# A change to a kernel

A Trainium2 kernel in raw Bass. Each change is traced through the code before it is run; then its result is given, and at the end why.

## The inputs

From the reference program:

~~~python
kernel_name = 'mk_decoder_preln_d2_seqx_r4_00baa5'
~~~

The reference program's inputs, by name, type and shape:

~~~text
x: float32 [2, 1024, 256]
ctx_768: float32 [2, 154, 192]
L0_attn_w_q: float32 [16, 16]
L0_attn_b_q: float32 [16, 16]
L0_attn_phi_q: float32 [16, 16]
L0_attn_w_k: float32 [16, 16]
L0_attn_b_k: float32 [16, 16]
L0_attn_phi_k: float32 [16, 16]
L0_attn_w_v: float32 [16, 16]
L0_attn_b_v: float32 [16, 16]
L0_attn_w_out: float32 [256]
L0_attn_b_out: float32 [256]
L0_xattn_ln1_g: float32 [256]
L0_xattn_ln1_b: float32 [256]
L0_xattn_ln2_g: float32 [192]
L0_xattn_ln2_b: float32 [192]
L0_xattn_Wq: float32 [256, 256]
L0_xattn_bq: float32 [256]
L0_xattn_Wk: float32 [192, 256]
L0_xattn_bk: float32 [256]
L0_xattn_Wv: float32 [192, 256]
L0_xattn_bv: float32 [256]
L0_xattn_Wo: float32 [256, 256]
L0_xattn_bo: float32 [256]
L0_ffn_gate_weight: float32 [8, 256]
L0_ffn_e_score_correction_bias: float32 [8]
L0_ffn_gate_proj: float32 [8, 128, 256]
L0_ffn_up_proj: float32 [8, 128, 256]
L0_ffn_down_proj: float32 [8, 256, 128]
L1_attn_q_w: float32 [256, 256]
L1_attn_q_b: float32 [256]
L1_attn_k_w: float32 [256, 256]
L1_attn_k_b: float32 [256]
L1_attn_v_w: float32 [256, 512]
L1_attn_v_b: float32 [512]
L1_attn_g_w: float32 [256, 512]
L1_attn_g_b: float32 [512]
L1_attn_o_w: float32 [512, 256]
L1_attn_o_b: float32 [256]
L1_xattn_Wq: float32 [256, 512]
L1_xattn_Wk: float32 [192, 512]
L1_xattn_Wv: float32 [192, 512]
L1_xattn_Wo: float32 [512, 256]
L1_xattn_bo: float32 [256]
L1_ffn_k0: bool [512, 1024]
L1_ffn_k1: bool [1024, 1024]
L1_ffn_k2: bool [1024, 256]
L1_ffn_s0: float32 []
L1_ffn_s1: float32 []
L1_ffn_s2: float32 []
~~~

## The kernel

This version passes the check below. Parts that the changes do not touch are left out, as marked.

~~~python
from contextlib import ExitStack
import itertools
import math
import numpy as np
import concourse.bass as bass
from concourse import mybir
from concourse.alu_op_type import AluOpType as ALU
ACT = mybir.ActivationFunctionType
F32 = mybir.dt.float32
F16 = mybir.dt.float16
BF16 = mybir.dt.bfloat16
U8 = mybir.dt.uint8
U32 = mybir.dt.uint32
AX_X = mybir.AxisListType.X
P = 128
B, S, D = 2, 1024, 256
NT = B * S // P
TB = S // P
# ... lines 19 to 47 left out
class Tally:
    def __init__(self, eng, sem):
        self.eng, self.sem, self.base, self.seen = eng, sem, 0, 0
    def mark(self, ins):
        ins.then_inc(self.sem, 1)
        self.seen += 1
# ... lines 54 to 57 left out
        self.before = self.base + self.seen
# ... lines 59 to 66 left out
RING = 24
ROOT2 = math.sqrt(2.0)
QUADS, SLOTS, EXPS = 8, 9, 12
RING = 24
ROOT2 = math.sqrt(2.0)
QUADS, SLOTS, EXPS = 8, 9, 12
RING = 24
# ... lines 74 to 76 left out
RING = 24
# ... lines 78 to 80 left out
RING = 24
ROOT2 = math.sqrt(2.0)
PER_RADIAN = TABLE / (2 * math.pi)
def table_attention(nc, x, ins, early, signals):
    with ExitStack() as ctx:
        sb = lambda n, s, d=F32: ctx.enter_context(nc.sbuf_tensor(f"t_{n}", s, d))
        sem = lambda n: signals.new(f"t_{n}")
# ... lines 88 to 101 left out
        of = sb("of", [P, 2, TB, P], F16)
# ... lines 103 to 112 left out
        quarter, half = sb("quarter", [P, 1]), sb("half", [P, 1])
# ... lines 114 to 116 left out
        s_par, s_row, s_const = sem("s_par"), sem("s_row"), sem("s_const")
        s_x = [sem(f"s_x{k}") for k in range(4)]
        s_v, s_g = sem("s_v"), sem("s_g")
        nm_ready, var_ready, mean_ready, rs_ready, xn_ready = sem("nm_ready"), sem("var_ready"), sem("mean_ready"), sem("rs_ready"), sem("xn_ready")
# ... lines 121 to 124 left out
        first, moved = sem("first"), [sem(f"moved{k}") for k in range(3)]
# ... lines 126 to 164 left out
        def _(sp):
            for j, n in enumerate(("w_q", "b_q", "phi_q", "w_k", "b_k", "phi_k")):
                sp.dma_start(params[j:j + 1, :], ins["L0_attn_" + n].rearrange("h d -> (h d)").unsqueeze(0)).then_inc(s_par, 16)
            for j, n in enumerate(("w_v", "b_v")):
                sp.dma_start(rows[:, j, :], ins["L0_attn_" + n].rearrange("h d -> (h d)").partition_broadcast(P)).then_inc(s_row, 16)
            for j, n in enumerate(("w_out", "b_out")):
                sp.dma_start(rows[:, 2 + j, :], ins["L0_attn_" + n].partition_broadcast(P)).then_inc(s_row, 16)
            early.load(sp, ins)
            def move(g, c, lo, hi, done):
                for dst, src in moves(g, c, lo, hi):
                    sp.dma_start(dst, src).then_inc(done, 16)
# ... lines 176 to 191 left out
        def _(g):
# ... lines 193 to 199 left out
            g.memset(half[:], 0.5).then_inc(s_const, 1)
# ... lines 201 to 204 left out
            def inverse_root(b):
                g.wait_ge(var_ready, b + 1)
                g.tensor_tensor(sm[:, 4, TB * b:TB * b + TB], sm[:, 3, TB * b:TB * b + TB], sm[:, 5, 0:TB], ALU.pow).then_inc(rs_ready, 1)
# ... lines 208 to 222 left out
        def _(v):
# ... lines 224 to 227 left out
            def sums(b, h, t0, t1):
                v.wait_ge(s_x[2 * b + h], 16)
                for t in range(TB * b + t0, TB * b + t1):
                    own.mark(v.bn_stats(st[:, t, :], x[:, t, :]))
            def variances(b):
                tiles = slice(TB * b, TB * b + TB)
# ... lines 234 to 240 left out
                v.scalar_tensor_tensor(s3, s1, 1.0 / D, s0, ALU.mult, ALU.add).then_inc(var_ready, 1)
                L(v.tensor_tensor(s2, me, mo, ALU.add))
                v.tensor_scalar(s2, s2, 0.5, None, ALU.mult).then_inc(mean_ready, 1)
            def offsets(b):
                tiles = slice(TB * b, TB * b + TB)
                v.wait_ge(rs_ready, b + 1)
                v.wait_ge(mean_ready, b + 1)
                v.scalar_tensor_tensor(sm[:, 0, tiles], sm[:, 2, tiles], -1.0, sm[:, 4, tiles], ALU.mult, ALU.mult).then_inc(nm_ready, 1)
            def normalise(t0, t1, done):
                for t in range(t0, t1):
                    v.tensor_scalar(xn[:, t], x[:, t, :], sm[:, 2, t:t + 1], sm[:, 4, t:t + 1],
                                    ALU.subtract, ALU.mult).then_inc(done, 1)
            def gains(dst, w):
                L(v.scalar_tensor_tensor(dst, w, -1.0, w, ALU.mult, ALU.max))
                L(v.tensor_scalar(dst, dst, 1.0, None, ALU.add))
                L(v.reciprocal(dst, dst))
            def row_gains(k, w, b, c):
                gains(rrow[:, k, c], rows[:, w, c])
                own.mark(v.tensor_scalar(rrow[:, k, c], rrow[:, k, c], PER_RADIAN, None, ALU.mult))
# ... lines 260 to 273 left out
            def angles(n, h=None):
                lo, hi = (0, S) if h is None else (512 * h, 512 * h + 512)
                v.wait_ge(stepped, AT[("turn", n, h)] + 1)
                for k in range(2):
                    ak = sines[:, S * k + lo:S * k + hi]
                    own.mark(v.scalar_tensor_tensor(ak, trow[:, lo:hi], cols[:, n % 2, 3 * k + 2:3 * k + 3], ak, ALU.mult, ALU.add))
# ... lines 280 to 304 left out
            def parts_free(n):
                for g in (2 * n - 2, 2 * n - 1):
                    v.wait_ge(moved[g % 3], moves_of(g))
                if n == 1:
                    v.wait_ge(first, 16 * 8)
            def pre_v(n):
                b, c = n // 2, slice(128 * (n % 2), 128 * (n % 2) + 128)
                by_head = lambda row: row[:, c].rearrange("p (h d) -> p h d", d=DH).unsqueeze(2).broadcast_to((P, 8, TB, DH))
                a4 = va[:].rearrange("p (h t d) -> p h t d", h=8, d=DH)
                rows_ = xn[:, TB * b:TB * b + TB, c].rearrange("p t (h d) -> p h t d", d=DH)
# ... lines 315 to 317 left out
                if n == 2:
                    v.wait_ge(xn_next, TB)
# ... lines 320 to 326 left out
            def post_v(n):
                b, heads = n // 2, slice(8 * (n % 2), 8 * (n % 2) + 8)
# ... lines 329 to 337 left out
            def front_o(g, j):
                v.wait_ge(ot_turned, 2 * g + j + 1)
                sums = ot[j][:].rearrange("p (t h d) -> p t h d", t=4, h=4)
                dst = ou[:, g // 2 % 2, 4 * j:4 * j + 4, 64 * (g % 2):64 * (g % 2) + 64].rearrange("p t (h d) -> p t h d", d=DH)
# ... lines 342 to 344 left out
                v.tensor_tensor(dst, sums[:, :, :, 0:DH], rec[:].unsqueeze(3).broadcast_to((P, 4, 4, DH)), ALU.mult).then_inc(ot_free, 1)
            def place_of(n):
                if n < 3:
                    return TB * (n // 2), TB, 128 * (n % 2), 128
                if n == 3:
                    return TB, TB, 128, 64
                return TB + 4 * (n - 4), 4, 192, 64
            def pre_o(n):
                t0, tiles, c0, wide = place_of(n)
                a, f, t_ = part_of(ou, n), part_of(of, n), part_of(tmp[:].rearrange("p (u t d) -> p u t d", u=1, d=P).broadcast_to((P, 2, TB, P)), n)
# ... lines 355 to 370 left out
            sums(0, 1, 4, TB)
# ... lines 372 to 380 left out
            own.mark(v.tensor_scalar(recs[:], recs[:], PER_RADIAN, None, ALU.mult))
            own.mark(v.tensor_scalar(by_k[:, :, :, 1], by_k[:, :, :, 1], PER_RADIAN, None, ALU.mult))
# ... lines 383 to 385 left out
            sums(1, 1, 4, TB)
# ... lines 387 to 399 left out
            v.wait_ge(s_row, 16 * 4)
            row_gains(0, 0, 1, slice(0, 128))
# ... lines 402 to 418 left out
            row_gains(0, 0, 1, slice(128, D))
            pre_v(1)
            row_gains(1, 2, 3, slice(0, D))
            v.wait_ge(rs_ready, 2)
            v.wait_ge(mean_ready, 2)
            normalise(TB, 2 * TB, xn_next)
# ... lines 425 to 460 left out
        def _(a):
            for b in range(B):
                for h in range(2):
                    t0 = TB * b + 4 * h
# ... lines 465 to 487 left out
            def waves(pre, n, done, w):
                a.wait_ge(pre, n)
                a.activation(w, w, ACT.Sin, scale=SIN_SCALE).then_inc(done, 1)
# ... lines 491 to 503 left out
            def move_sines(h):
                a.wait_ge(bent, 2 * pieces_of(0, h))
                for dst, src in moves(0, 1, 512 * h, 512 * h + 512):
                    a.dma_start(dst, src).then_inc(moved[0] if h else first, 16)
            a.wait_ge(nm_ready, 1)
            for t in range(4, TB):
# ... lines 510 to 512 left out
            for h in range(2):
# ... lines 514 to 517 left out
                a.activation(piece(frac), piece(frac), ACT.Square, bias=half[:]).then_inc(squared, 1)
# ... lines 519 to 544 left out
        def _(t):
# ... lines 546 to 550 left out
            def turn_step(n, h=None):
# ... lines 552 to 555 left out
                for i in range(TB) if h is None else range(4 * h, 4 * h + 4):
                    if n == 0:
                        t.wait_ge(xn_late if i >= 4 else xn_ready, i % 4 + 1)
                    if n == 2 and i == 0:
                        t.wait_ge(xn_next, TB)
                    last = t.transpose(sc[s % 2][:, P * i:P * i + P], xn[:, TB * b + i, P * c:P * c + P], ident[:])
                last.then_inc(filled, 1)
            def exp_step(e):
                s = AT[("exp", e, None)]
                g = e // EXPS
                if e == 0:
                    t.wait_ge(recs_ready, 1)
                    t.wait_ge(first, 16 * 8)
# ... lines 569 to 573 left out
                for part, (of_k, of_q) in itertools.product(range(2), ((0, 0), (0, 1), (1, 0))):
                    for slot, h, k in chunks:
                        pieces = PIECES[slot % SLOTS]
                        if part < len(pieces):
                            j, i, at, w = pieces[part]
                            r = slice(32 * h, 32 * h + 32)
# ... lines 580 to 644 left out
class Rows:
    RING = 4
    def __init__(self, nc, ctx, signals, name, x, room):
        sb = lambda n, s, d=F32: ctx.enter_context(nc.sbuf_tensor(f"{name}_{n}", s, d))
        sem = lambda n: signals.new(f"{name}_{n}")
# ... lines 650 to 655 left out
        self.first = room[:, 1536:2560].bitcast(F16).rearrange("p (c n) -> p c n", c=4)
        self.alternate = False
        self.s_c, self.var_ready, self.rs_ready, self.nm_ready, self.xh_ready, self.xn_ready, self.turned, self.xT_ready = (
            sem(n) for n in ("s_c", "var_ready", "rs_ready", "nm_ready", "xh_ready", "xn_ready", "turned", "xT_ready"))
    def adopt(self, later, alternate=False):
        self.later, self.alternate = later, alternate
    def block(self, b):
        if self.alternate:
            return self.later if b % 2 else self.first
        return self.first if b == 0 else self.later[:, :, BT * (b - 1):BT * b]
# ... lines 666 to 668 left out
    def span(self, b):
        n = BT // P
        return slice(n * b, n * b + n)
    def constants(self, g):
        g.memset(self.sm[:, 4, :], -0.5).then_inc(self.s_c, 1)
    def power(self, g, b):
        t = self.span(b)
        g.wait_ge(self.s_c, 1)
        g.wait_ge(self.var_ready, b + 1)
        g.tensor_tensor(self.sm[:, 3, t], self.sm[:, 2, t], self.sm[:, 4, t], ALU.pow).then_inc(self.rs_ready, 1)
# ... lines 679 to 682 left out
    def statistics(self, v, own, t0, t1):
        for k in range(t0, t1):
            own.mark(v.bn_stats(self.st[:, k, :], self.x[:, k, :]))
    def spread(self, v, own, b):
        t, sm, L = self.span(b), self.sm, own.link
# ... lines 688 to 693 left out
        v.scalar_tensor_tensor(sm[:, 2, t], sm[:, 1, t], 1.0 / D, sm[:, 0, t], ALU.mult, ALU.add).then_inc(self.var_ready, 1)
        v.wait_ge(self.var_ready, b + 1)
        L(v.tensor_tensor(sm[:, 1, t], me, mo, ALU.add))
        L(v.tensor_scalar(sm[:, 1, t], sm[:, 1, t], 0.5, None, ALU.mult))
    def offsets(self, v, b):
        t, sm = self.span(b), self.sm
        v.wait_ge(self.rs_ready, b + 1)
# ... lines 701 to 707 left out
    def low(self, v, own, n):
        for t in (2 * n, 2 * n + 1):
            wait(v, self.xn_ready, t - 1)
            own.mark(v.tensor_scalar(self.xn[:, t % 2, :], self.x[:, t, :], self.sm[:, 1, t:t + 1], self.sm[:, 3, t:t + 1], ALU.subtract, ALU.mult))
# ... lines 712 to 726 left out
class Opening:
    SPANS, FIRST = ((0, 4), (4, 10), (10, NT)), 2
    def __init__(self, signals, x, room):
        sem = lambda n: signals.new(f"op_{n}")
        self.x = x
        self.xn = room[:, 0:512].rearrange("p (t d) -> p t d", t=2)
        self.xT = room[:, 512:1024].bitcast(F16).rearrange("p (t c k) -> p t c k", t=2, c=4)
# ... lines 734 to 736 left out
        self.made, self.var_ready, self.rs_ready, self.nm_ready, self.normed, self.x_turned, self.x_high, self.x_split = (
            sem(n) for n in ("made", "var_ready", "rs_ready", "nm_ready", "normed", "x_turned", "x_high", "x_split"))
# ... lines 739 to 744 left out
    def power(self, g, n):
        t, sm = slice(*self.SPANS[n]), self.sm
        g.wait_ge(self.var_ready, n + 1)
        g.tensor_tensor(sm[:, 3, t], sm[:, 2, t], sm[:, 5, t], ALU.pow).then_inc(self.rs_ready, 1)
    def statistic(self, v, own, t):
        own.mark(v.bn_stats(self.st[:, t, :], self.x[:, t, :]))
# ... lines 751 to 753 left out
    def spread(self, v, own, n):
        t, sm, L = slice(*self.SPANS[n]), self.sm, own.link
# ... lines 756 to 761 left out
        v.scalar_tensor_tensor(sm[:, 2, t], sm[:, 1, t], 1.0 / D, sm[:, 0, t], ALU.mult, ALU.add).then_inc(self.var_ready, 1)
        L(v.tensor_tensor(sm[:, 4, t], me, mo, ALU.add))
    def offsets(self, v, n):
        t, sm = slice(*self.SPANS[n]), self.sm
        v.wait_ge(self.rs_ready, n + 1)
# ... lines 767 to 779 left out
    def high(self, a, t, ps):
        a.wait_ge(self.x_turned, t + 1)
        a.copy(self.xT[:, t % 2, 0:2, :], ps[:, 0:D].rearrange("p (c k) -> p c k", c=2)).then_inc(self.x_high, 1)
    def low(self, v, t, ps):
        v.wait_ge(self.x_high, t + 1)
        v.tensor_tensor(self.xT[:, t % 2, 2:4, :], ps[:, 0:D].rearrange("p (c k) -> p c k", c=2), self.xT[:, t % 2, 0:2, :], ALU.subtract).then_inc(self.x_split, 1)
    def project(self, t_, t, keys, psq):
# ... lines 787 to 789 left out
        for ec in range(4):
            for c in range(2):
                for px, pw in ((0, 0), (0, 1), (1, 0)):
                    last = t_.matmul(psq[:, P * ec:P * ec + P], keys.wq16[:, pw, c, P * ec:P * ec + P], self.xT[:, t % 2, 2 * px + c, :],
                                     start=(ec + c + px + pw == 0), stop=(c + px == 2), skip_group_check=True)
        last.then_inc(self.q_ready, 1)
    def copy_q(self, a, t, psq):
        a.wait_ge(self.q_ready, t + 1)
        a.mul(self.qT[:, t % 2].rearrange("p c k -> p (c k)"), psq[:], QSCALE).then_inc(self.q_copied, 1)
class Early:
# ... lines 800 to 807 left out
    def load(self, sp, ins):
        pre = "L0_xattn_"
        for dst, src, s in ((self.cT, ins["ctxT"], self.s_ctx), (self.wk, ins[pre + "Wk"], self.s_w), (self.wv, ins[pre + "Wv"], self.s_w)):
            sp.dma_start(dst[:, 0, :], src[0:P]).then_inc(s, 16)
            sp.dma_start(dst[0:CK - P, 1, :], src[P:CK]).then_inc(s, 16)
        for dst, nm in ((self.wqT, "WqT"), (self.wo, "Wo")):
            sp.dma_start(dst, ins[pre + nm].rearrange("(c p) d -> p c d", p=P)).then_inc(self.s_w, 16)
        col = lambda nm: ins[pre + nm].rearrange("(c p) -> p c", p=P)
        for j, nm in enumerate(("bk", "bv", "bq")):
            sp.dma_start(self.bias[:, j, :], col(nm), allow_slow_non_contiguous=True).then_inc(self.s_vec, 16)
        for j, nm in enumerate(("ln1_g", "ln1_b")):
            sp.dma_start(self.gain[:, :, j], col(nm), allow_slow_non_contiguous=True).then_inc(self.s_vec, 16)
        for j, nm in enumerate(("ln2_g", "ln2_b")):
            v_ = ins[pre + nm]
# ... lines 822 to 827 left out
class Keys:
# ... lines 829 to 835 left out
        sem = lambda n: signals.new(f"ck_{n}")
# ... lines 837 to 841 left out
        self.in_high, self.in_split, self.made, self.bo_hi, self.bo_ready = (sem(n) for n in ("in_high", "in_split", "made", "bo_hi", "bo_ready"))
        self.prod, self.high_set, self.k_used, self.used, self.padded = (sem(n) for n in ("prod", "high_set", "k_used", "used", "padded"))
    def borrow(self, ahead, cT, psum):
        full = ahead.xT.bitcast(F32)[:]
# ... lines 846 to 861 left out
    def load(self, sp, ins):
        pre = "L1_xattn_"
        for dst, nm, s in ((self.wk, "Wk", self.s_wk), (self.wv, "Wv", self.s_wv)):
            sp.dma_start(dst[:, 0, :], ins[pre + nm][0:P]).then_inc(s, 16)
            sp.dma_start(dst[0:CK - P, 1, :], ins[pre + nm][P:CK]).then_inc(s, 16)
# ... lines 867 to 915 left out
    def bias_high(self, a):
        a.wait_ge(self.s_bo, 2 * 16)
        a.wait_ge(self.made, 5)
        r = slice(self.LO_ROW, self.LO_ROW + 1)
        a.mul(self.bo_high[r], self.bo[r], WGAIN).then_inc(self.bo_hi, 1)
        a.mul(self.bo16[0:1], self.bo[0:1], WGAIN).then_inc(self.bo_hi, 1)
    def bias_low(self, v):
        r = slice(self.LO_ROW, self.LO_ROW + 1)
# ... lines 924 to 939 left out
    def step_product(self, t_, i):
# ... lines 941 to 958 left out
        elif kind == "vo":
            b, h = c
            r = slice(64 * (h % 2), 64 * (h % 2) + 64)
# ... lines 962 to 976 left out
def single_attention(nc, x, ins, lent, keys, ahead, early, routes, signals):
    SCALE = E1 ** -0.5
    PAIRS, RINGS = NT // 2, 4
# ... lines 980 to 983 left out
    with ExitStack() as ctx:
        sb = lambda n, s, d=F32: ctx.enter_context(nc.sbuf_tensor(f"c0_{n}", s, d))
        sem = lambda n: signals.new(f"c0_{n}")
# ... lines 987 to 1001 left out
        xn, xT = sb("xn", [P, 4, D]), sb("xT", [P, RINGS, 4, 2 * P], F16)
# ... lines 1003 to 1006 left out
        spare = xT[:, 2:4].rearrange("p a b n -> p (a b n)")
# ... lines 1008 to 1012 left out
        made, s_v, s_g = sem("made"), sem("s_v"), sem("s_g")
        var_ready, rs_ready, nm_ready, normed, x_turned, x_high, x_split = (
            sem(n) for n in ("var_ready", "rs_ready", "nm_ready", "normed", "x_turned", "x_high", "x_split"))
# ... lines 1016 to 1032 left out
        KV = [(kfull, k16, 0, c) for c in range(2)] + [(vfull, v16, 1, c) for c in range(2)]
# ... lines 1034 to 1060 left out
        def _(g):
            own = Tally(g, s_g)
            def power(n):
                t = slice(*SPANS[n])
                g.wait_ge(var_ready, n + 1)
                g.tensor_tensor(sm[:, 3, t], sm[:, 2, t], sm[:, 5, t], ALU.pow).then_inc(rs_ready, 1)
# ... lines 1067 to 1091 left out
        def _(v):
            own = Tally(v, s_v)
            L = own.link
            def statistics(n):
                for t in range(*SPANS[n]):
                    own.mark(v.bn_stats(st[:, t, :], x[:, t, :]))
            def spread(stat, s, n, again, done):
# ... lines 1099 to 1105 left out
                v.scalar_tensor_tensor(s[:, 2], s[:, 1], grow / n, s[:, 0], ALU.mult, ALU.add).then_inc(done, 1)
                L(v.tensor_tensor(s[:, 4], me, mo, ALU.add))
            def x_spread(n):
                t = slice(*SPANS[n])
                spread(st[:, t], sm[:, :, t], D, True, var_ready)
            def offsets(n):
                t = slice(*SPANS[n])
                v.wait_ge(rs_ready, n + 1)
# ... lines 1114 to 1133 left out
            def x_low(p):
                if inside(p):
                    v.wait_ge(x_high, p + 1)
                    v.tensor_tensor(xT[:, p % RINGS, 2:4, :], psx[:].rearrange("p (c k) -> p c k", c=2), xT[:, p % RINGS, 0:2, :], ALU.subtract).then_inc(x_split, 1)
# ... lines 1138 to 1171 left out
            for k in range(3):
                src, n = tokens(k)
                v.wait_ge(c_turned, 1 + k // 2)
                own.mark(v.bn_stats(cst[0:n, k, :], src))
# ... lines 1176 to 1196 left out
            own.mark(v.tensor_tensor(qb[:, :, 0], extra[:, 500:502], early.bias[:, 2, :], ALU.add))
# ... lines 1198 to 1206 left out
            r = slice(LO, LO + 1)
# ... lines 1208 to 1247 left out
        def _(a):
# ... lines 1249 to 1257 left out
            def high_x(p):
                if inside(p):
                    a.wait_ge(x_turned, p + 1)
                    wait(a, scored, p - RINGS + 1)
                    a.copy(xT[:, p % RINGS, 0:2, :], psx[:].rearrange("p (c k) -> p c k", c=2)).then_inc(x_high, 1)
            def kv(n):
                dst, parts, j, c = KV[n]
# ... lines 1265 to 1267 left out
                a.activation(dst[:, c, :], KV_BANK[n], ACT.Identity, bias=add_, scale=1.0 / WGAIN).then_inc(kv_high, 1)
# ... lines 1269 to 1305 left out
            for dst in (c16[0:r, 0, 1, :], full[0:r, 1, :]):
                last = a.activation(dst, back(1), ACT.Identity, bias=early.c_gain[0:r, 1, 1:2], scale=early.c_gain[0:r, 1, 0:1])
# ... lines 1308 to 1320 left out
            r = slice(LO, LO + 1)
# ... lines 1322 to 1356 left out
        def _(t_):
# ... lines 1358 to 1383 left out
            def score(p):
                if inside(p):
# ... lines 1386 to 1388 left out
                    for i in range(2):
                        d = pss[:, q, CTX * i:CTX * i + CTX]
                        for c in range(2):
                            for px, pw in THREE:
                                mm(d, xT[:, r, 2 * px + c, P * i:P * i + P], A[:, pw, c, b, :], start=(i + c + px + pw == 0), stop=False, skip_group_check=True)
# ... lines 1394 to 1492 left out
def headed_attention(nc, x, ins, keys, signs, rows, opening, signals):
# ... lines 1494 to 1497 left out
    RING, LAST = 5, NT - 1
# ... lines 1499 to 1501 left out
    with ExitStack() as ctx:
        sb = lambda n, s, d=F32: ctx.enter_context(nc.sbuf_tensor(f"c1_{n}", s, d))
        sem = lambda n: signals.new(f"c1_{n}")
# ... lines 1505 to 1511 left out
        psx, psq, pss, pso = ps("psx", [P, 512]), ps("psq", [P, 512]), ps("pss", [P, RING, 512]), ps("pso", [P, 512])
# ... lines 1513 to 1520 left out
        ROW_BANKS = (psx.bitcast(F16)[:, 512:1024], psq.bitcast(F16)[:, 0:512])
# ... lines 1522 to 1526 left out
        def turned(t, j):
            return (pso, psq, pso)[j][:] if t == 0 else pss[:, (3, 4, 0)[j]]
# ... lines 1529 to 1661 left out
        def _(a):
# ... lines 1663 to 1669 left out
            def copy_q(t):
                if inside(t) and t >= opening.FIRST:
                    wait(a, scored, 2 * (t - 1))
                    wait(a, two_scored, t - 1)
                    opening.copy_q(a, t, psq)
# ... lines 1675 to 1719 left out
        def _(t_):
# ... lines 1721 to 1725 left out
            def project(t):
                if inside(t) and t >= opening.FIRST:
                    if t == 3:
                        t_.wait_ge(p_split, 2)
                    opening.project(t_, t, keys, psq)
            def score(t):
                if inside(t):
                    b, q = t // TB, t % 2
                    t_.wait_ge(q_copied, t + 1)
                    for n, h in enumerate(ORDER):
# ... lines 1736 to 1740 left out
                        r = slice(64 * (h % 2), 64 * (h % 2) + 64)
# ... lines 1742 to 1759 left out
            def output(t):
                if inside(t):
                    b, q = t // TB, t % 2
# ... lines 1763 to 1794 left out
class Lent:
# ... lines 1796 to 1802 left out
        self.limit, self.after = sb("limit", [P, NE]), sb("after", [P, NE, NE])
        self.cwT, self.pick = sb("cwT", [P, B * S], F16), sb("pick", [P, NE, P], F16)
        self.made = signals.new("gw_made")
# ... lines 1806 to 1815 left out
        own.link(g.affine_select(out=self.pick[:], in_=self.pick[:], compare_op=ALU.not_equal, fill=1.0 / WSCALE, base=0,
                                 pattern=[[-1, NE], [0, P]], channel_multiplier=1))
        g.affine_select(out=self.pick[:], in_=self.pick[:], compare_op=ALU.not_equal, fill=1.0 / WSCALE, base=-NE,
                        pattern=[[-1, NE], [0, P]], channel_multiplier=1).then_inc(self.made, 1)
    def load(self, sp, ins, which):
        for j in which:
            n = ("gateT", "upT", "downT")[j]
            if j < 2:
                dst, src = self.raw[:, j, :].rearrange("p (c k) -> p c k", c=2), ins[n].rearrange("(c p) e i -> p c (e i)", p=P)
            else:
                dst, src = self.raw[:, 2, :], ins[n].rearrange("i e d -> i (e d)")
            sp.dma_start(dst, src).then_inc(self.landed[j], 16)
    def piece(self, n):
        c = slice(1024 * (n % 2), 1024 * (n % 2) + 1024)
# ... lines 1830 to 1839 left out
class Routes(Rows):
# ... lines 1841 to 1843 left out
        sem = lambda n: signals.new(f"mr_{n}")
# ... lines 1845 to 1888 left out
    def among(self, v, own, vals, n, top, lent):
        TPB, L = BT // P, own.link
# ... lines 1891 to 1895 left out
        own.mark(v.tensor_reduce(top, above, AX_X, ALU.add))
# ... lines 1897 to 1900 left out
        TPB, L = BT // P, own.link
# ... lines 1902 to 1910 left out
        t, L = self.span(b), own.link
# ... lines 1912 to 1920 left out
def experts(nc, x, ins, lent, ahead, routes, signals):
    with ExitStack() as ctx:
        sb = lambda n, s, d=F32: ctx.enter_context(nc.sbuf_tensor(f"m_{n}", s, d))
        sem = lambda n: signals.new(f"m_{n}")
        ps = lambda n, s, d=F32: ctx.enter_context(nc.psum_tensor(f"m_{n}", s, d))
        TPB = BT // P
        routes.adopt(sb("xT", [P, 4, BT * (NBLK - 1)], F16))
# ... lines 1928 to 1941 left out
        s_v, s_g, made = sem("s_v"), sem("s_g"), sem("made")
# ... lines 1943 to 2104 left out
HR, KD, VD = 16, 16, 32
# ... lines 2106 to 2109 left out
def tables():
    f = np.float32
    half = (f(1.0) / np.power(f(10000.0), np.linspace(0.0, 1.0, KD // 2, dtype=f))).astype(f)
    angle = np.repeat(half, 2)
# ... lines 2114 to 2120 left out
    cos, sin = np.cos(turn)[:, None, :], (np.sin(turn) * sign)[:, None, :]
    lay = lambda a: np.ascontiguousarray(a.reshape(TB, P, -1).transpose(1, 0, 2).astype(f))
    rcos = lay(np.stack([cos * q_gain, cos * k_gain], 1))
    rsin = lay(np.stack([sin * q_gain, sin * k_gain], 1))
# ... lines 2125 to 2128 left out
    return {"ret_cos": rcos, "ret_sin": rsin, "ret_floor": floor, "ret_keep": keep}
class Ahead:
    SPANS = ((0, 4), (4, 12), (12, NT))
    NB = 1536 + D
    LO_ROW = 32
    def __init__(self, nc, ctx, signals, x):
        sb = lambda n, s, d=F32: ctx.enter_context(nc.sbuf_tensor(f"ra_{n}", s, d))
        sem = lambda n: signals.new(f"ra_{n}")
        self.x = x
        self.st, self.sm = sb("st", [P, NT, 6]), sb("sm", [P, 5, NT])
        self.xn = sb("xn", [P, 2, D])
        self.xT = sb("xT", [P, 4, B * S], F16)
        self.ident = sb("ident", [P, P])
        self.w16, self.wo16 = sb("w16", [P, 2, 2, 1536], F16), sb("wo16", [P, 2, 4, D], F16)
        self.bhi, self.b16 = sb("bhi", [P, self.NB], F16), sb("b16", [P, self.NB], F16)
        self.one16 = sb("one16", [P, P], F16)
        self.mean = sb("mean", [P, 2 * HR])
        self.tab0 = sb("tab0", [P, 2, 512])
        self.made, self.var_ready, self.rs_ready = sem("made"), sem("var_ready"), sem("rs_ready")
        self.normed, self.turned, self.nm_ready = sem("normed"), sem("turned"), sem("nm_ready")
        self.high_done, self.ready = sem("high_done"), sem("ready")
# ... lines 2150 to 2162 stand in the diff
        self.last = room[:, 4096:4096 + 1536]
        self.brow = room[:, 5632:5632 + D]
    def load(self, sp, ins):
        sp.dma_start(self.rawo, ins["L1_attn_o_w"].rearrange("(c p) n -> p c n", p=P)).then_inc(self.s_o, 16)
        n = 0
        for nm, w in (("q", 256), ("k", 256), ("v", 512), ("g", 512)):
            sp.dma_start(self.raw[:, :, n:n + w], ins[f"L1_attn_{nm}_w"].rearrange("(c p) n -> p c n", p=P)).then_inc(self.s_w, 16)
            sp.dma_start(self.last[:, n:n + w], ins[f"L1_attn_{nm}_w"][D - 1:D].broadcast_to((P, w))).then_inc(self.s_last, 16)
            n += w
        for row in (0, self.LO_ROW):
            sp.dma_start(self.brow[row:row + 1], ins["L1_attn_o_b"].unsqueeze(0)).then_inc(self.s_b, 16)
        n = 0
        sp.wait_ge(self.s_w, 4 * 16)
        for nm, w in (("q", 256), ("k", 256), ("v", 512), ("g", 512)):
            sp.dma_start(self.raw[P - 1:P, 1, n:n + w], ins[f"L1_attn_{nm}_b"].unsqueeze(0)).then_inc(self.s_row, 16)
# ... lines 2178 to 2183 stand in the diff
        own.link(g.memset(self.sm[:, 4, :], -0.5))
        own.link(g.memset(self.xn[:, :, D - 1:D], 1.0))
        own.link(g.memset(self.ident[:], 0.0))
        g.affine_select(out=self.ident[:], in_=self.ident[:], compare_op=ALU.not_equal, fill=1.0, base=0,
                        pattern=[[-1, P]], channel_multiplier=1).then_inc(self.made, 1)
    def fold(self, g, j):
        c = slice(512 * j, 512 * j + 512)
        g.wait_ge(self.s_w, 4 * 16)
        g.wait_ge(self.s_last, 4 * 16)
        g.tensor_tensor(self.raw[:, 0, c], self.raw[:, 0, c], self.last[:, c], ALU.subtract).then_inc(self.folded, 1)
        g.tensor_tensor(self.raw[0:P - 1, 1, c], self.raw[0:P - 1, 1, c], self.last[0:P - 1, c], ALU.subtract).then_inc(self.folded, 1)
    def power(self, g, n):
        t = slice(*self.SPANS[n])
        g.wait_ge(self.var_ready, n + 1)
        g.tensor_tensor(self.sm[:, 3, t], self.sm[:, 2, t], self.sm[:, 4, t], ALU.pow).then_inc(self.rs_ready, 1)
    def statistics(self, v, own, k0, k1):
        for t in range(k0, k1):
            own.mark(v.bn_stats(self.st[:, t, :], self.x[:, t, :]))
    def spread(self, v, own, n):
        t = slice(*self.SPANS[n])
        sm, L = self.sm, own.link
# ... lines 2205 to 2210 left out
        v.scalar_tensor_tensor(sm[:, 2, t], sm[:, 1, t], 1.0 / D, sm[:, 0, t], ALU.mult, ALU.add).then_inc(self.var_ready, 1)
        v.wait_ge(self.var_ready, n + 1)
        L(v.tensor_tensor(sm[:, 1, t], me, mo, ALU.add))
        L(v.tensor_scalar(sm[:, 1, t], sm[:, 1, t], 0.5, None, ALU.mult))
    def center(self, v, t):
        v.wait_ge(self.rs_ready, 1 + sum(t >= a for a, _ in self.SPANS[1:]))
# ... lines 2217 to 2219 left out
    def offsets(self, v, n):
        t = slice(*self.SPANS[n])
        v.wait_ge(self.rs_ready, n + 1)
# ... lines 2223 to 2234 left out
    def high(self, a, t, ps):
        a.wait_ge(self.turned, t + 1)
        a.copy(self.xT[:, 0:2, P * t:P * t + P], ps[:, 0:2 * P].rearrange("p (c k) -> p c k", c=2)).then_inc(self.high_done, 1)
    def low(self, v, t, ps):
        v.wait_ge(self.high_done, t + 1)
        v.tensor_tensor(self.xT[:, 2:4, P * t:P * t + P], ps[:, 0:2 * P].rearrange("p (c k) -> p c k", c=2),
                        self.xT[:, 0:2, P * t:P * t + P], ALU.subtract).then_inc(self.ready, 1)
# ... lines 2242 to 2249 left out
    def two(self, part, t):
        return self.xT[:, 2 * part:2 * part + 2, P * t:P * t + 2 * P].rearrange("p c (i k) -> p i c k", i=2)
# ... lines 2252 to 2257 left out
    def project_first(self, t_, ps):
        t_.wait_ge(self.w_split, 3)
        t_.wait_ge(self.ready, 4)
        todo = [(self.xT[:, 2 * px + c, 0:P], self.w16[:, pw, c, 0:512]) for c in range(2) for px, pw in ((0, 0), (0, 1), (1, 0))]
# ... lines 2262 to 2264 left out
    def rotate_first(self, v, ps):
        own = Tally(v, self.s_rot)
        pair = lambda a: a.rearrange("p (n k) -> p n k", k=2)
        cos, sin, rb = self.tab0[:, 0], self.tab0[:, 1], self.raw[:, 0, 0:512]
        v.wait_ge(self.w_split, 3)
        v.wait_ge(self.s_tab, 2 * 16)
        v.wait_ge(self.qk_ready, 1)
        own.mark(v.tensor_tensor(pair(rb)[:, :, 0], pair(ps)[:, :, 1], pair(sin)[:, :, 0], ALU.mult))
        own.link(v.tensor_tensor(pair(rb)[:, :, 1], pair(ps)[:, :, 0], pair(sin)[:, :, 1], ALU.mult))
        own.link(v.tensor_tensor(ps, ps, cos, ALU.mult))
        v.tensor_tensor(ps, ps, rb, ALU.add).then_inc(self.rot_done, 1)
# ... lines 2276 to 2285 left out
    def weights(self, j):
        c = slice(512 * j, 512 * j + 512)
        return self.raw[:, :, c], self.w16[:, 0, :, c], self.w16[:, 1, :, c]
    def weights_high(self, a, j, n):
        raw, hi, _ = self.weights(j)
        a.wait_ge(self.folded, 2 * j + 2)
        a.wait_ge(self.s_row, 4 * 16)
# ... lines 2293 to 2299 left out
    def on_vector(self, v, own, event, added, ps):
        L = own.link
# ... lines 2302 to 2305 left out
        if event == (0, 7):
            v.wait_ge(self.folded, 4)
            v.wait_ge(self.s_row, 4 * 16)
# ... lines 2309 to 2318 left out
        if event == (1, 7):
            r = slice(self.LO_ROW, self.LO_ROW + 1)
# ... lines 2321 to 2348 left out
    def on_scalar(self, a, event, ps):
# ... lines 2350 to 2356 left out
        if event == (1, 5):
            a.wait_ge(self.s_b, 2 * 16)
            a.wait_ge(self.made, 3)
            r = slice(self.LO_ROW, self.LO_ROW + 1)
# ... lines 2361 to 2374 left out
def retention(nc, x, ins, ahead, opening, keys, signals):
    with ExitStack() as ctx:
        sb = lambda n, s, d=F32: ctx.enter_context(nc.sbuf_tensor(f"r_{n}", s, d))
        sem = lambda n: signals.new(f"r_{n}")
        ps = lambda n, s, d=F32: ctx.enter_context(nc.psum_tensor(f"r_{n}", s, d))
        psq, psv = ps("psq", [P, 512]), ps("psv", [P, 512])
# ... lines 2381 to 2384 left out
        xT, w16, wo16, b16, one16 = ahead.xT, ahead.w16, ahead.wo16, ahead.b16, ahead.one16
        ROTS = 3
        rcos, rsin = sb("rcos", [P, TB, 512]), sb("rsin", [P, TB, 512])
        rfloor, keep = sb("rfloor", [P, TB, HR]), sb("keep", [P, 4])
        rowtile, id16 = sb("rowtile", [P, 4]), sb("id16", [P, P], F16)
        rb = sb("rb", [P, 512])
# ... lines 2391 to 2403 left out
        s_norm, s_next, s_tab, s_v, s_g, s_c = sem("s_norm"), sem("s_next"), sem("s_tab"), sem("s_v"), sem("s_g"), sem("s_c")
# ... lines 2405 to 2411 left out
        def inside(t):
            return 0 <= t < NT
        def turned_parts(t):
            return rot[:, t % ROTS] if t else ahead.rot0
        def upto(eng, s, n):
            if n > 0:
                eng.wait_ge(s, min(n, NT))
        STEPS = range(-2, NT + 3)
        FIRST = 4
        block = ctx.enter_context(nc.Block())
        @block.sync
# ... lines 2423 to 2429 stand in the diff
        def _(g):
            own = Tally(g, s_g)
            own.link(g.memset(rowtile[:], 0.0))
            for h in range(4):
                own.link(g.memset(rowtile[32 * h:32 * h + 32, h:h + 1], 1.0))
            own.link(g.memset(id16[:], 0.0))
            g.affine_select(out=id16[:], in_=id16[:], compare_op=ALU.not_equal, fill=1.0, base=0,
                            pattern=[[-1, P]], channel_multiplier=1).then_inc(s_c, 1)
            g.memset(v16[:, :, 0, :, VD:VC], 1.0).then_inc(s_c, 1)
            g.memset(v16[:, :, 1, :, VD:VC], 0.0).then_inc(s_c, 1)
            ahead.power(g, 2)
# ... lines 2441 to 2449 left out
            def split_state(t):
                if inside(t) and t % TB != TB - 1:
# ... lines 2452 to 2478 left out
        def _(v):
# ... lines 2480 to 2494 left out
            def x_low(t):
                if inside(t) and t >= FIRST:
                    ahead.low(v, t, psq)
            def gate(t):
                if inside(t):
# ... lines 2500 to 2503 left out
                    if t == NT - 1:
                        opening.low(v, 0, psq)
# ... lines 2506 to 2508 left out
                    v.tensor_tensor(z[:].rearrange("p (h d) -> p h d", h=HR), heads,
                                    sm[:, q, 2, :].unsqueeze(2).broadcast_to((P, HR, VD)), ALU.mult).then_inc(z_ready, 1)
            def centre(t):
                if inside(t):
                    q = t % 2
                    v.wait_ge(s_norm, 2 * 16)
                    v.wait_ge(sq_done, t + 1)
                    wait(v, pow_done, t - 1)
                    total = sq[:, :, VD]
                    L(v.scalar_tensor_tensor(total, total, VD * EPS, rfloor[:, t % TB, :], ALU.mult, ALU.max))
                    v.tensor_reduce(sm[:, q, 1, :], sq[:], AX_X, ALU.add).then_inc(sq_used, 1)
# ... lines 2520 to 2535 stand in the diff
                    parts = turned_parts(t)[:, 0:2]
                    v.wait_ge(rot_high, t + 1)
                    v.tensor_tensor(parts[:, :, :, KD:2 * KD], psq[:].rearrange("p (a h d) -> p a h d", a=2, h=HR),
                                    parts[:, :, :, 0:KD], ALU.subtract).then_inc(rot_low, 1)
            def state(t):
                if inside(t):
                    v.wait_ge(d_ready, t + 1)
                    wait(v, o_ready, t - 2)
                    v.wait_ge(s_norm, 2 * 16)
                    new = psd[:, 0:4 * VC].rearrange("p (g d) -> p g d", g=4)
                    if t % TB:
                        v.wait_ge(kept_state, t)
# ... lines 2548 to 2585 left out
        def _(a):
# ... lines 2587 to 2601 left out
            def copy_turned(t, n, turned, done):
                if inside(t):
# ... lines 2604 to 2606 left out
                    which, wide = (slice(0, 1), 512) if n == 0 else (slice(1, 3), 1024)
                    a.copy(qkT[:, t % 2, which].rearrange("p a g m -> p (a g m)"), ptr16[:, 0:wide]).then_inc(done, 1)
            def rotated_high(t):
                if inside(t) and t:
# ... lines 2611 to 2613 left out
                    a.copy(turned_parts(t)[:, 0:2, :, 0:KD], psq[:].rearrange("p (a h d) -> p a h d", a=2, h=HR)).then_inc(rot_high, 1)
# ... lines 2615 to 2639 left out
            def x_high(t):
                if inside(t) and t >= FIRST:
                    ahead.high(a, t, psq)
# ... lines 2643 to 2645 left out
            for s in STEPS:
# ... lines 2647 to 2655 left out
                if s == NT + 1:
                    opening.copy_q(a, 0, psq)
# ... lines 2658 to 2663 left out
                if s == NT:
                    opening.high(a, 0, psq)
# ... lines 2666 to 2671 left out
        def _(t_):
            mm = t_.matmul
            t_.wait_ge(ahead.made, 3)
            def score(t, half):
                if inside(t):
                    q = t % 2
                    if half == 0:
# ... lines 2679 to 2682 left out
                    for g in range(4):
                        for j in range(2):
                            h = 2 * half + j
                            r = slice(32 * h, 32 * h + 32)
                            mm(pss[:, j, P * g:P * g + P], qkT[r, q, 1, g, :], qkT[r, q, 0, g, :], start=(g == 0), stop=False, skip_group_check=True)
                        for j in range(2):
                            h = 2 * half + j
                            r = slice(32 * h, 32 * h + 32)
                            last = mm(pss[:, j, P * g:P * g + P], qkT[r, q, 2, g, :], qkT[r, q, 0, g, :], start=False, stop=True, skip_group_check=True)
                    last.then_inc(scored, 1)
            def weigh(t):
                if inside(t):
# ... lines 2695 to 2697 left out
                    if t % TB:
# ... lines 2699 to 2701 left out
                    for g in range(4):
                        bank, c0 = g // 2, 4 * VC * (g % 2)
                        if t % TB:
# ... lines 2705 to 2707 left out
                        for h in range(4):
                            for pa, pv in ((0, 0), (0, 1), (1, 0)):
                                last = mm(pso[:, bank, c0 + VC * h:c0 + VC * h + VC], att[:, q, pa, h, g, :], v16[:, q, pv, 4 * g + h, :],
                                          start=(t % TB == 0 and g % 2 == 0 and h + pa + pv == 0), stop=(pa == 1), skip_group_check=True)
                    last.then_inc(pv_done, 1)
            def project(t, d, c0, done):
                todo = [(xT[:, 2 * px + c, P * t:P * t + P], w16[:, pw, c, c0:c0 + 512]) for c in range(2) for px, pw in ((0, 0), (0, 1), (1, 0))]
                for i, (l, r) in enumerate(todo):
                    last = mm(d, l, r, start=(i == 0), stop=(i == len(todo) - 1))
                last.then_inc(done, 1)
            def qk(t):
                if inside(t) and t:
                    upto(t_, ahead.ready, t + (2 if t + 1 >= FIRST else 1))
                    wait(t_, rot_low, t)
                    project(t, psq[:], 0, qk_ready)
# ... lines 2723 to 2746 left out
            def turn_qk(t, n, done):
                if inside(t):
# ... lines 2749 to 2760 left out
                    last.then_inc(done, 1)
# ... lines 2762 to 2769 left out
            def turn_x(t):
                if inside(t) and t >= FIRST:
                    t_.wait_ge(rot_low, t - 1)
                    ahead.turn(t_, t, psq)
# ... lines 2774 to 2786 left out
            for s in STEPS:
# ... lines 2788 to 2796 left out
                if s == NT + 1:
                    opening.project(t_, 0, keys, psq)
# ... lines 2799 to 2803 left out
                if s == NT:
                    t_.wait_ge(rot_low, NT)
                    t_.wait_ge(lo_done, 2 * NT)
                    opening.turn(t_, 0, psq)
# ... lines 2808 to 2812 left out
class Signs:
    def __init__(self, nc, ctx, signals):
        sb = lambda n, s, d=F32: ctx.enter_context(nc.sbuf_tensor(f"fs_{n}", s, d))
        sem = lambda n: signals.new(f"fs_{n}")
# ... lines 2817 to 2819 left out
        self.landed, self.own, self.differed = [sem(f"landed{j}") for j in range(4)], sem("own"), sem("differed")
        self.mix = sb("mix", [P, 3, C1 // 2, F2 // 2], F16)
        self.id16, self.made, self.mixed = sb("id16", [P, P], F16), sem("made"), sem("mixed")
# ... lines 2823 to 2833 left out
        own = Tally(v, self.own)
        L = own.link
# ... lines 2836 to 2867 left out
        to, left, right, op = todo[n]
        g.tensor_tensor(to, left, right, op).then_inc(self.mixed, 1)
    def on_scalar(self, a, s):
# ... lines 2871 to 2874 left out
        if s in (8, 9):
            c = slice(4 * (s - 8), 4 * (s - 8) + 4)
            a.wait_ge(self.landed[2], 16)
            a.activation(self.w[2][:, c], self.k[2][:, c], ACT.Copy, bias=-1.0, scale=2.0).then_inc(self.expanded[2], 1)
def signed_ffn(nc, x, ins, out, signs, rows, keys, room, signals):
    with ExitStack() as ctx:
        sb = lambda n, s, d=F32: ctx.enter_context(nc.sbuf_tensor(f"f_{n}", s, d))
        sem = lambda n: signals.new(f"f_{n}")
# ... lines 2883 to 2924 left out
        def out_part(u, half, side, part):
            c = HC * half + 2 * (u % UNITS)
# ... lines 2927 to 2962 left out
        def _(v):
            own = Tally(v, s_v)
            def raw_low(b, i):
                src, dst = raw_parts(b, i)
                v.wait_ge(r_high, 8 * b + i + 1)
                v.scalar_tensor_tensor(dst[:, 1], src, 0.0, dst[:, 0], ALU.max, ALU.subtract).then_inc(r_split, 1)
# ... lines 2969 to 2991 left out
            def low(u, half, side, high, split, src):
                v.wait_ge(high, u + 1)
                v.scalar_tensor_tensor(out_part(u, half, side, 1), src, 0.0, out_part(u, half, side, 0), ALU.max, ALU.subtract).then_inc(split, 1)
# ... lines 2995 to 3067 left out
        def _(a):
            def raw_high(b, i):
                n, (src, dst) = CHUNKS[i], raw_parts(b, i)
# ... lines 3071 to 3076 left out
                a.activation(dst[:, 0], src, ACT.Relu).then_inc(r_high, 1)
# ... lines 3078 to 3089 left out
            def keep(u, done, into, freed, kept):
                a.wait_ge(done, u + 1)
# ... lines 3092 to 3099 left out
            def high(u, half, side, ready, done, src):
                a.wait_ge(ready, u + 1)
                wait(a, summed, TPB * (u // UNITS - 1))
                a.activation(out_part(u, half, side, 0), src, ACT.Relu).then_inc(done, 1)
# ... lines 3104 to 3161 left out
        def _(t_):
# ... lines 3163 to 3179 left out
            def product(u, bank, first, left, right, done):
                into = halves(bank)
                for i in range(2):
                    m = P * (2 * (u % UNITS) + i)
                    for c in range(HC):
                        for part in range(2):
                            last = mm(into[:, i, :], left[:, c, m:m + P], right(u // UNITS % 2, part, c), start=(first and i + c + part == 0),
                                      stop=(c == HC - 1 and part == 1), skip_group_check=True)
                last.then_inc(done, 1)
# ... lines 3189 to 3306 left out
        of = lambda: Signals(pool)
# ... lines 3308 to 3347 left out
    for to, n in (("gateT", "gate_proj"), ("upT", "up_proj"), ("downT", "down_proj")):
# ... lines 3349 to 3359 left out
    ins = {n: nc.dram_tensor("in_" + n, v.shape, mybir.dt.from_np(v.dtype), kind="ExternalInput").ap() for n, v in arrays.items()}
# ... lines 3361 to 3364 left out
~~~

## The check

Each version is built for the chip and then run in the instruction-level simulator with its race detector on. The run must end, and the outputs must be finite and agree with the reference within bounds. A version can fail by a data race, a semaphore race, a deadlock, NaN or inf, wrong values, a read of memory that it has not written, or a refusal by the build. The simulator fills memory that was never written with NaN and refuses most reads of bytes that still belong to an earlier tile.

## Change 1, to the kernel above

~~~diff
--- before.py
+++ after.py
@@ -2150,13 +2150,14 @@
         self.o_high, self.o_split, self.centred, self.w_high, self.w_split = (
             sem(n) for n in ("o_high", "o_split", "centred", "w_high", "w_split"))
         self.b_high, self.b_ready = sem("b_high"), sem("b_ready")
+        self.tab1 = [self.xT.bitcast(F32)[:, 2 * j:2 * j + 2, 4 * P:6 * P] for j in range(2)]
         self.rot0 = self.xT[:, 0:3, B * S - 2 * HR * KD:B * S].rearrange("p w (h d) -> p w h d", h=HR)
         self.s_rot, self.qk_ready, self.rot_done, self.rot_high, self.rot_low, self.swapped = (
             sem(n) for n in ("s_rot", "qk_ready", "rot_done", "rot_high", "rot_low", "swapped"))
     def borrow(self, lent, signals):
         sem = lambda n: signals.new(f"ra_{n}")
         self.s_w, self.s_o, self.s_b, self.s_tab = sem("s_w"), sem("s_o"), sem("s_b"), sem("s_tab")
-        self.s_last, self.s_row, self.folded = sem("s_last"), sem("s_row"), sem("folded")
+        self.s_last, self.s_row, self.folded, self.s_second = sem("s_last"), sem("s_row"), sem("folded"), sem("s_second")
         room = lent.raw[:].rearrange("p a b -> p (a b)")
         self.raw = room[:, 0:3072].rearrange("p (c n) -> p c n", c=2)
         self.rawo = room[:, 3072:4096].rearrange("p (c n) -> p c n", c=4)
@@ -2178,6 +2179,8 @@
             n += w
         sp.dma_start(self.tab0[:, 0], ins["ret_cos"][:, 0]).then_inc(self.s_tab, 16)
         sp.dma_start(self.tab0[:, 1], ins["ret_sin"][:, 0]).then_inc(self.s_tab, 16)
+        for dst, nm in zip(self.tab1, ("cos", "sin")):
+            sp.dma_start(dst, ins["ret_" + nm][:, 1].rearrange("p (a n) -> p a n", a=2)).then_inc(self.s_second, 16)
     def constants(self, g, own):
         g.memset(self.one16[:], 1.0).then_inc(self.made, 1)
         g.memset(self.b16[:], 0.0).then_inc(self.made, 1)
@@ -2423,7 +2426,7 @@
         def _(sp):
             for dst, nm in ((rfloor, "floor"), (keep, "keep")):
                 sp.dma_start(dst[:], ins["ret_" + nm]).then_inc(s_norm, 16)
-            for some, done in ((slice(1, 3), s_next), (slice(3, TB), s_tab), (slice(0, 1), s_tab)):
+            for some, done in ((slice(2, 3), s_next), (slice(3, TB), s_tab), (slice(0, 2), s_tab)):
                 for dst, nm in ((rcos, "cos"), (rsin, "sin")):
                     sp.dma_start(dst[:, some], ins["ret_" + nm][:, some]).then_inc(done, 16)
         @block.gpsimd
@@ -2520,16 +2523,18 @@
             def rotate(t):
                 if inside(t) and t:
                     q, c = t % 2, t % TB
-                    pair = lambda a: a.rearrange("p (n k) -> p n k", k=2)
-                    cos, sin = rcos[:, c, :], rsin[:, c, :]
-                    for first, done, n in ((1, s_next, 2), (3, s_tab, 4)):
+                    half = lambda a: a.rearrange("p (a n) -> p a n", a=2)
+                    pair = lambda a: a.rearrange("p a (n k) -> p a n k", k=2)
+                    cos, sin = ahead.tab1 if t == 1 else (half(rcos[:, c, :]), half(rsin[:, c, :]))
+                    q_, rb_ = half(psq[:]), half(rb[:])
+                    for first, done, n in ((1, ahead.s_second, 2), (2, s_next, 2), (3, s_tab, 4)):
                         if t == first:
                             v.wait_ge(done, n * 16)
                     v.wait_ge(qk_ready, t + 1)
                     wait(v, rot_low, t)
-                    own.mark(v.tensor_tensor(pair(rb[:])[:, :, 0], pair(psq[:])[:, :, 1], pair(sin)[:, :, 0], ALU.mult))
-                    L(v.tensor_tensor(pair(rb[:])[:, :, 1], pair(psq[:])[:, :, 0], pair(sin)[:, :, 1], ALU.mult))
-                    L(v.tensor_tensor(psq[:], psq[:], cos, ALU.mult))
+                    own.mark(v.tensor_tensor(pair(rb_)[:, :, :, 0], pair(q_)[:, :, :, 1], pair(sin)[:, :, :, 0], ALU.mult))
+                    L(v.tensor_tensor(pair(rb_)[:, :, :, 1], pair(q_)[:, :, :, 0], pair(sin)[:, :, :, 1], ALU.mult))
+                    L(v.tensor_tensor(q_, q_, cos, ALU.mult))
                     v.tensor_tensor(psq[:], psq[:], rb[:], ALU.add).then_inc(rot_done, 1)
             def rotated_low(t):
                 if inside(t) and t:
~~~

### Trace

1. Hunks in order.
   - `Ahead.__init__`: `self.tab1`, two F32 views of `self.xT`, a buffer `[P, 4, B * S]` F16.
   - `Ahead.borrow`: a new semaphore `s_second`.
   - `Ahead.load`: two added DMAs on the sync queue, row 1 of `ret_cos` and `ret_sin` into `tab1`, each adding 16 to `s_second`.
   - `retention`, sync block: `s_next` now covers row 2 only; `s_tab` covers rows 3 to 7, then rows 0 to 1.
   - `rotate`: tile 1 reads `tab1`, later tiles read `rcos`/`rsin`. All three multiplications use a `[P, 2, 256]` form of `psq` and `rb`. The waits move to t = 1, 2 and 3.

2. Shape and bytes of `tab1`. `xT` has four planes of 2048 F16, so `bitcast(F32)` gives `[P, 4, 1024]`. The same bitcast on the handle appears in `full = ahead.xT.bitcast(F32)[:]`. The slice `[:, 2 * j:2 * j + 2, 4 * P:6 * P]` is planes 0-1 (cos) or 2-3 (sin), F32 columns 512 to 767. In F16 that is columns 1024 to 1535, the columns of tiles 8 to 11. Each view holds 2 × 256 = 512 floats, one row of a table. Nothing is out of bounds and no space is added.

3. Does `tab1` overlap `rot0`? `rot0` is `self.xT[:, 0:3, B * S - 2 * HR * KD:B * S]`, with 2·16·16 = 512, so columns 1536 to 2047. `tab1` ends at 1535. They are adjacent and disjoint.

4. The DMAs. `ins["ret_" + nm][:, 1]` is `[P, 512]`, because `lay` yields `[P, TB, 512]`. Its rearrangement with a=2 is `[P, 2, 256]`, equal to the destination. Dim 0 carries the partitions, the later destination step of 1024 floats stays inside the partition row, and the inner run is contiguous. Element 256a + n goes to half a, column n. The Trainium skill asks for partitions through dim 0 only, and this form keeps to that.

5. Is the destination free when these DMAs run? Tiles 0 to 3 of `xT` belong to the early part: `project_first` waits `ready` 4 and reads columns 0 to 127, while `x_high` and `x_low` in `retention` start at `FIRST = 4`. Tiles 8 to 11 are therefore written later, by `retention`. An earlier user is `Keys.borrow`, through `full`. `keys` is an argument of `single_attention` and not of `experts`, whereas `Ahead.load` fills `lent.raw`, the raw expert weights that must already have been consumed. The call of `load` and the room given to `Routes` are left out, so another borrower of these columns in that interval cannot be excluded. No printed line shows one.

6. Are the later writes into tiles 8 to 11 ordered after `rotate(1)` reads `tab1`? Tile 8 is the first. `ahead.high(a, 8, psq)` waits `self.turned` at 9. The transpose for it is issued after `t_.wait_ge(rot_low, t - 1)`, which is 7. Counting tile 0 as one, that is `rotated_low` of tiles 0 to 6. `rotated_low(1)` waits `rot_high` at 2, and the scalar copy behind that consumes rotated `psq`.
   The rotated result is signalled by the final add, `.then_inc(rot_done, 1)`, which follows the two `L(...)` multiplications on the vector queue. Both table reads precede it: sin in the marked and first linked instruction, cos in the second linked one. Is the cos read complete when the add runs? The add overwrites `psq`, which the cos product has just written. `L` is the link that separates dependent instructions, and the same chain with the same `L` calls stood before the change.
   So the chain reads, `rot_done`, `rot_high`, `rot_low`, `turned`, scalar write is closed. `low(8)` writes planes 2-3 after `high_done` 9, later still. Tiles 9 to 11 wait for larger counts.

7. Does anything read tiles 8 to 11 as activations while they hold tables? `project(t, ...)` reads `xT[:, ..., P * t:P * t + P]`. `qk(8)` waits `ahead.ready` at `t + 2 = 10`, so tile 8 has been split by then. For the low tiles only their own columns are read.

8. Semaphore counts.
   - `ahead.s_second` gets 2 × 16 = 32, and `rotate(1)` waits `2 * 16`.
   - `s_next` gets 32 from row 2, and t = 2 waits 32.
   - `s_tab` gets two slices × two tables = 64, and t = 3 waits 64.
   - All are full-count waits, as the Trainium skill requires for DMA completion. `ahead.s_tab` still receives two DMAs, matching `v.wait_ge(self.s_tab, 2 * 16)` in `rotate_first`; it is named apart from the `retention` semaphore.

9. Row coverage by trips. t = 1 uses `tab1`. t = 2 uses row 2 after `s_next`. t = 3 to 7 use rows 3 to 7 after `s_tab`. t = 8 has c = 0 and t = 9 has c = 1, both in `slice(0, 2)` under `s_tab`, already waited at t = 3 on the same queue. t = 15 uses row 7. No row is read before its load.

10. Is `s_second` still valid in `retention`? It is made by the `signals` handed to `borrow`, and its neighbours `s_w`, `s_tab` and `s_row` are waited only inside `Ahead` methods. If that object ended with `experts`, the count could be cleared before `rotate(1)` waits. The `Signals` class and the call of `borrow` are left out. Among the printed lines, nothing clears it. This stays an open risk.

11. Operands of the multiplications. `half(psq[:])` is `[P, 2, 256]`; `pair` makes `[P, 2, 128, 2]`; fixing the last index gives `[P, 2, 128]` for output, input and table alike. With n = 256, k = 2, a pair never straddles the halves, since 256 is even, so the swap matches the old flat form. `tab1` with plane step 1024 and inner step 1 splits the same way.
    Each instruction has one PSUM input (`psq`) and one SBUF input, within the one-PSUM-input rule that the Trainium skill gives for VectorE. Writes are F32. In the third, output `q_` equals input `q_` element by element, as before. Three free-pattern dims at most are used. The local `half` and `pair` are confined to `rotate`.

12. Added DMAs and their neighbours on the sync queue: they follow the two `tab0` loads and carry no wait of their own, so nothing new blocks there. `rotate(1)` waits only on DMAs issued in an earlier stage, so no cycle arises.

13. Weighing. Shapes, rows, counts and overlaps agree. The riskiest new access is the reuse of tiles 8 to 11 of `xT` as tables, closed by `t_.wait_ge(rot_low, t - 1)` before the transpose of tile 8. What remains are unseen lines, the life of `s_second` and possible borrowers of `xT` during `experts`; neither is shown to fail. The forecast is a pass.

Verdict before the run: it passes the check (chance of passing: 73 in 100).

### Result

The version failed with a semaphore race.

~~~text
SemaphoreRace: Pool (I-6730) clears semaphore 109:ra_s_second from 32 to 0 but is not ordered after these increments of it, which may then land after it:
  SP (I-4561) (incremented it to 16)
  SP (I-4562) (incremented it to 32)
~~~

## Trying a fix

Step 10 already found this risk. The message confirms it: Pool I-6730 clears 109:ra_s_second from 32 while SP I-4561 and I-4562 stay unobserved. Their full count must be awaited beside ra_s_tab's, within the same lifetime; rotate(1), on the same Vector queue, must not wait on it.

~~~diff
--- before.py
+++ after.py
@@ -2277,4 +2277,5 @@
         own.link(v.tensor_tensor(ps, ps, cos, ALU.mult))
         v.tensor_tensor(ps, ps, rb, ALU.add).then_inc(self.rot_done, 1)
+        v.wait_ge(self.s_second, 2 * 16)
     def parts_first(self, ps):
         return self.rot0[:, 0:2], ps.rearrange("p (a h d) -> p a h d", a=2, h=HR)
@@ -2528,5 +2529,5 @@
                     cos, sin = ahead.tab1 if t == 1 else (half(rcos[:, c, :]), half(rsin[:, c, :]))
                     q_, rb_ = half(psq[:]), half(rb[:])
-                    for first, done, n in ((1, ahead.s_second, 2), (2, s_next, 2), (3, s_tab, 4)):
+                    for first, done, n in ((2, s_next, 2), (3, s_tab, 4)):
                         if t == first:
                             v.wait_ge(done, n * 16)
~~~

`rotate_first` already waits on `s_tab`, made and loaded beside `s_second`, so the clear should follow the new full-count wait too. The Vector engine then knows both tables landed before rotate(1), and no wait remains on the cleared count. Both DMAs need nothing from `rotate_first`, so no cycle appears. A left-out user of tiles 8 to 11 of `xT` could still show as a hidden overlap; that is the main remaining risk. Chance of passing: 84 in 100.

The patched version passed the check.

The pass confirms that a full-count wait in `rotate_first` orders both increments before the clear; the patched version was not run on a chip. The patch cures the fault. The increments are "unobserved" only before the clear: the failing `rotate` does wait on `s_second`. That `s_second` shares the lifetime of `s_tab`, and that the clear follows `rotate_first`, was inferred: the `Signals` class, the calls and the clear are left out. Given up: overlap of these loads with Vector work after `rotate_first`. Creating `s_second` in `__init__` is another possible repair.

## Why change 1 failed

A clear must come after every earlier increment. For the increments that these two sync DMAs make, some engine has to wait for the full count, and the clear has to come after that wait. The message reports that the clear was not ordered after the two increments. Before the change row 1 came under `s_next`, made and waited on in `retention`.

On a chip, a DMA's increments are complete only when its data has landed, as the Trainium skill states. A late one would spoil the cleared count, and an early clear would leave `rotate(1)` waiting; harm is likely, not run.

The trace in hindsight. Step 10 went wrong in its weighing. It asked the right question, "If that object ended with `experts`, the count could be cleared before `rotate(1)` waits", and noticed that some neighbours are waited on only inside `Ahead` methods. It then left this as "an open risk" with "nothing clears it", and step 13 forecast a pass.

The printed code pointed to the answer by its split, though the clear itself is not printed. `__init__` and `borrow` each take their own `signals`. `ahead.made` and `ahead.ready`, waited on in `retention`, are made in `__init__`. The names made in `borrow` come together with views of `lent.raw`, and no printed line of `retention` waits on the older ones directly. Among the printed lines, `s_second` alone broke that division.

Step 8 found the counts right, which they are, but a count is useful only while the semaphore lives. Step 12 says that `rotate(1)` waits only on DMAs issued in an earlier stage and concludes only that no cycle arises; it did not ask whether the semaphore outlives that crossing. In the patched version the tables still cross from one stage to the next, while the wait on `s_second` stays in `rotate_first`, before the crossing.

To carry over. When a change adds a semaphore whose increments and wait stand in different stages, check which `signals` object makes it, and that every wait on it, with one that covers all its increments where sync DMAs make them, as here, comes before that object's semaphores are cleared.
